# A change to a kernel

A Trainium2 kernel in raw Bass. Each change is traced through the code before it is run; then its result is given, and at the end why.

## The reference

~~~python
import numpy as np
import jax
import jax.numpy as jnp
def _softmax(x, axis=-1):
    return jax.nn.softmax(x, axis=axis)
def _gelu(x):
    return jax.nn.gelu(x, approximate=True)
def _silu(x):
    return jax.nn.silu(x)
def _sigmoid(x):
    return jax.nn.sigmoid(x)
def _layernorm(x, axis=-1, eps=1e-05):
    m = jnp.mean(x, axis=axis, keepdims=True)
    v = jnp.var(x, axis=axis, keepdims=True)
    return (x - m) / jnp.sqrt(v + eps)
def _scatter_add(tgt, idx, src, axis=0):
    return tgt.at[idx].add(src)
def _segment_sum(src, seg, n):
    return jax.ops.segment_sum(src, seg, n)
kernel_name = 'mk_adj_resnorm_d2_adj_r2_045291'
def setup_inputs(seed: int=0):
    np.random.seed(seed)
    _w = jnp.asarray
    def _rec_inputs():
        import jax
        import jax.numpy as jnp
        _gk = jax.random.key(seed)
        x = -8.776e-05 + 1 * jax.random.normal(jax.random.fold_in(_gk, 1), (10000, 128), jnp.float32)
        _a = jax.random.bernoulli(jax.random.fold_in(_gk, 2), 0.0002, (10000, 10000))
        _a = jnp.logical_or(_a, jnp.eye(10000, dtype=bool))
        _af = _a.astype(jnp.float32)
        _af = _af * jax.random.uniform(jax.random.fold_in(_gk, 3), (10000, 10000), jnp.float32, 0.05, 1)
        adj = _af
        return (x, adj)
    x, adj = _rec_inputs()
    def _L0_gnn_setup():
        import jax, jax.numpy as jnp
        import numpy as np
        N_USER = 10000
        N_ITEM = 10000
        HID = 128
        key = jax.random.key(seed)
        k1, k2, k3, k4, k5, k6, k7 = jax.random.split(key, 7)
        scale = 1.0 / np.sqrt(HID)
        return {'user_feat': jax.random.normal(k1, (N_USER, HID), dtype=jnp.float32), 'item_feat': jax.random.normal(k2, (N_ITEM, HID), dtype=jnp.float32), 'adj': jax.random.uniform(k3, (N_USER, N_ITEM), dtype=jnp.float32), 'W_item': jax.random.uniform(k4, (HID, HID), dtype=jnp.float32, minval=-scale, maxval=scale), 'b_item': jax.random.uniform(k5, (HID,), dtype=jnp.float32, minval=-scale, maxval=scale), 'W_user': jax.random.uniform(k6, (HID, HID), dtype=jnp.float32, minval=-scale, maxval=scale), 'b_user': jax.random.uniform(k7, (HID,), dtype=jnp.float32, minval=-scale, maxval=scale)}
    _L0_gnn_all = _L0_gnn_setup()
    _L0_gnn_in = {k: v for k, v in _L0_gnn_all.items() if k in ('item_feat', 'W_item', 'b_item', 'W_user', 'b_user')}
    del _L0_gnn_all
    def _L1_gnn_setup():
        import jax, jax.numpy as jnp
        import numpy as np
        N = 4096
        F_IN = 128
        F_OUT = 128
        key = jax.random.key(seed)
        k1, k2, k3 = jax.random.split(key, 3)
        H = jax.random.normal(k1, (N, F_IN), dtype=jnp.float32)
        A_tilde = jax.random.uniform(k2, (N, N), dtype=jnp.float32)
        limit = np.sqrt(6.0 / (F_IN + F_OUT)).astype(np.float32)
        W = jax.random.uniform(k3, (F_IN, F_OUT), dtype=jnp.float32, minval=-limit, maxval=limit)
        return {'H': H, 'A_tilde': A_tilde, 'W': W}
    _L1_gnn_all = _L1_gnn_setup()
    _L1_gnn_in = {k: v for k, v in _L1_gnn_all.items() if k in ('W',)}
    del _L1_gnn_all
    return {'x': x, 'adj': adj, 'L0_gnn_item_feat': _L0_gnn_in['item_feat'], 'L0_gnn_W_item': _L0_gnn_in['W_item'], 'L0_gnn_b_item': _L0_gnn_in['b_item'], 'L0_gnn_W_user': _L0_gnn_in['W_user'], 'L0_gnn_b_user': _L0_gnn_in['b_user'], 'L1_gnn_W': _L1_gnn_in['W']}
def reference(x, adj, L0_gnn_item_feat, L0_gnn_W_item, L0_gnn_b_item, L0_gnn_W_user, L0_gnn_b_user, L1_gnn_W):
    import jax
    import jax.numpy as jnp
    def _L0_gnn_ref(user_feat, item_feat, adj, W_item, b_item, W_user, b_user):
        import jax, jax.numpy as jnp
        import numpy as np
        N_USER = 10000
        N_ITEM = 10000
        HID = 128
        h = item_feat @ W_item.T + b_item
        b = user_feat @ W_user.T + b_user
        return jax.nn.relu(adj @ h + b)
    def _L1_gnn_ref(H, A_tilde, W):
        import jax, jax.numpy as jnp
        import numpy as np
        N = 4096
        F_IN = 128
        F_OUT = 128
        d_inv_sqrt = jnp.sum(A_tilde, axis=1) ** (-0.5)
        A_norm = d_inv_sqrt[:, None] * A_tilde * d_inv_sqrt[None, :]
        H_next = A_norm @ H @ W
        return jax.nn.relu(H_next)
    x = _layernorm(x + _L0_gnn_ref(x, L0_gnn_item_feat, adj, L0_gnn_W_item, L0_gnn_b_item, L0_gnn_W_user, L0_gnn_b_user), axis=-1)
    x = _layernorm(x + _L1_gnn_ref(x, adj, L1_gnn_W), axis=-1)
    return x
_drawn_inputs = setup_inputs
def setup_inputs(seed=0):
    import zlib
    import numpy as np
    out = dict(_drawn_inputs(seed))
    spreads = {}
    factors = {}
    for name, (base, spread) in spreads.items():
        noise = np.random.default_rng([zlib.crc32(name.encode()), seed]).standard_normal(out[name].shape)
        drawn = base * np.exp(spread * noise) if base else spread * noise
        out[name] = jnp.asarray(drawn.astype(out[name].dtype))
    for name, factor in factors.items():
        out[name] = (out[name] * factor).astype(out[name].dtype)
    return out
~~~

## The kernel

This version passes the check below. Parts that the changes do not touch are left out, as marked.

~~~python
from contextlib import ExitStack
import concourse.bass as bass
from concourse import mybir
P = 128
F32 = mybir.dt.float32
BF16 = mybir.dt.bfloat16
U32 = mybir.dt.uint32
I32 = mybir.dt.int32
ALU = mybir.AluOpType
ACT = mybir.ActivationFunctionType
AX_X = mybir.AxisListType.X
EPS = 1e-5
GROUP = 4
NB = 20
PIECES = 4
SLOTS = 16
CH = 3
RING = 4
# ... lines 19 to 22 left out
def gnn_kernel(nc, x, adj, item, W_item, b_item, W_user, b_user, W1, out):
    N, D = x.shape
    assert D == P
    NT = -(-N // P)
    TAIL0 = N - P
    NFULL = N // P
    REST = N - NFULL * P
    PAIRS = (NT - 1) // 2
    assert NT == 2 * PAIRS + 1 and 0 < REST
    C = D + 1
    CW = N // NB
    HALF = CW // 2
    BPP = NB // PIECES
    PW = N // PIECES
    NE = CH * P
    OWN = (CH - 1) * P
    GROUPS = -(-NT // GROUP)
    RING2 = 2 * GROUP
    NF = 2 + SLOTS
    assert CW * NB == N and NB % PIECES == 0 and NB <= 24 and CW <= 512
    x1_dram = nc.dram_tensor("x1_scratch", (N, D), F32, kind="Internal").ap()
    y_dram = nc.dram_tensor("y_scratch", (N, D), F32, kind="Internal").ap()
    adj_flat = adj.rearrange("a (b o) -> (a b) o", o=1)
    with ExitStack() as ctx:
# ... lines 47 to 50 left out
        def sem(name):
            return ctx.enter_context(nc.semaphore(name))
        adj_rows = [sb(f"adj_rows{b}", [P, N]) for b in range(2)]
        feat = sb("feat", [P, NT, C])
        xall = feat[:, :, 0:D]
        signs = [sb(f"signs{p}", [P, PW], BF16) for p in range(PIECES)]
        sgn = [sb(f"sgn{b}", [P, PIECES]) for b in range(2)]
        pow2 = sb("pow2", [P, NB, P], BF16)
        ident = sb("ident", [P, P])
        before = sb("before", [P, P])
# ... lines 61 to 78 left out
        sgnsum = sb("sgnsum", [P, 1])
        bad = sb("bad", [P, 1])
# ... lines 81 to 85 left out
        code = sb("code", [P, CH])
        col = sb("col", [P, CH])
        jix = [sb(f"jix{b}", [P, CH], U32) for b in range(RING)]
        rel = [sb(f"rel{b}", [P, CH], U32) for b in range(RING)]
        vix = [sb(f"vix{b}", [P, CH], U32) for b in range(RING)]
        tile_base = [sb(f"tile_base{b}", [P, CH], U32) for b in range(RING)]
# ... lines 92 to 100 left out
        rall = sb("rall", [P, NT * CH])
        vall = sb("vall", [P, NT * CH])
        valid = sb("valid", [P, NT * CH])
        vraw = [sb(f"vraw{b}", [P, CH]) for b in range(RING)]
        G = [sb(f"G{b}", [P, CH + 1, P]) for b in range(RING)]
        M = [sb(f"M{b}", [P, CH + 1, P]) for b in range(2)]
        diag = sb("diag", [P, NT])
        row_key = sb("row_key", [P, NT])
        all_found = sb("all_found", [P, 1])
        listed = sb("listed", [P, 1])
# ... lines 111 to 121 left out
        dinv = sb("dinv", [P, NT])
# ... lines 123 to 131 left out
        psM = bank[0:2]
# ... lines 133 to 135 left out
        psF4 = psF[:, 0:CH * NF].rearrange("p (q f) -> p q f", f=NF)
        s_zero = sem("zeros_set")
# ... lines 138 to 140 left out
        s_x = sem("x_landed")
        s_wT = sem("weights_transposed")
        s_wTc = sem("weightsT_copied")
        s_adj = [[sem(f"adj_landed{b}{p}") for p in range(PIECES)] for b in range(2)]
        s_sign = [sem(f"signs_written{p}") for p in range(PIECES)]
        s_fold = [sem(f"signs_folded{p}") for p in range(PIECES)]
        s_mread = [sem(f"masks_read{b}") for b in range(2)]
        s_find = sem("find_steps")
        s_codes = sem("row_codes_ready")
        s_small = sem("offsets_ready")
        s_ent = sem("entry_steps")
# ... lines 152 to 157 stand in the diff
        s_own = [sem(f"own_rows_landed{b}") for b in range(RING)]
        s_diag = sem("diagonal_landed")
        s_val = sem("values_masked")
        s_M = sem("scatter_ready")
        s_xs = sem("x_tile_copied")
        s_xt = sem("x_transposed")
        s_xTc = sem("xT_copied")
# ... lines 165 to 172 left out
        s_yst = [sem(f"y_stored{b}") for b in range(2)]
# ... lines 174 to 179 left out
        s2_G = [sem(f"y_rows_gathered{b}") for b in range(RING)]
        s2_own = [sem(f"own_y_rows_landed{b}") for b in range(RING)]
# ... lines 182 to 193 left out
        s2_ost = [sem(f"out_stored{b}") for b in range(2)]
        GB = 4
        widths = [P] * NFULL + [REST]
        groups = [list(range(g, min(g + GB, NT))) for g in range(0, NT, GB)]
# ... lines 198 to 201 left out
        blkT = [G[b][:, :, :].rearrange("p a b -> p (a b)") for b in range(2)]
# ... lines 203 to 217 left out
        L = [dict(
            adj=[sem(f"d_adj_landed{l}{b}") for b in range(2)],
# ... lines 220 to 233 left out
        def tiles(eng, body):
            for b in range(2):
                body(b, 0, b, b * P)
            with eng.Fori(1, PAIRS) as k:
                for b in range(2):
                    body(2 * k + b, k, b, k * (2 * P) + b * P)
            body(NT - 1, PAIRS, 0, TAIL0)
        def stage(k, b, lag):
# ... lines 242 to 249 stand in the diff
            kk = k + (b - lag) // RING2
            p = (b - lag) % RING2
            return RING2 * kk + p, 2 * kk + p // RING, p % RING, 4 * kk + p // 2, p % 2, kk, p // GROUP
        def iterations(eng, body, lag, ring=RING):
            head = -(-lag // ring)
            for i in range(head * ring):
                body(i // ring, i % ring)
            with eng.Fori(head, NT // ring) as k:
                for b in range(ring):
# ... lines 259 to 275 stand in the diff
            sp.dma_start(W1sb[:, :], W1).then_inc(s_w, 16)
            sp.wait_ge(s_const, NCONST)
            sp.dma_start(bias2[0:1, 0:D], b_item.rearrange("(a n) -> a n", a=1)).then_inc(s_w, 16)
            sp.dma_start(bias2[1:2, 0:D], b_user.rearrange("(a n) -> a n", a=1)).then_inc(s_w, 16)
# ... lines 280 to 290 stand in the diff
                sp.wait_ge(s_yst[0], 16 * (PAIRS + 1))
                sp.wait_ge(s_yst[1], 16 * PAIRS)
                def own_y(k, b):
# ... lines 294 to 300 stand in the diff
                sp.dma_start(iv, item[0:NFULL * P, :].rearrange("(b p) d -> p b d", p=P)).then_inc(d_item, 16)
                sp.dma_start(adj_rows[0][0:REST, 0:D], item[NFULL * P:N, :]).then_inc(d_item, 16)
                for l in range(2):
                    S = L[l]
                    if l == 0:
                        sp.wait_ge(d_it, NT)
                    else:
                        for b, n in ((0, PAIRS + 1), (1, PAIRS)):
                            sp.wait_ge(d_yst[b], 16 * n)
                            sp.wait_ge(d_x1st[b], 16 * n)
                        sp.dma_start(feat[:, 0:NFULL, 0:D],
                                     y_dram[0:NFULL * P, :].rearrange("(b p) d -> p b d", p=P)).then_inc(d_y2, 16)
                        sp.dma_start(feat[0:REST, NFULL, 0:D], y_dram[NFULL * P:N, :]).then_inc(d_y2, 16)
                    def tile(t, k, b, r0):
                        sp.wait_ge(S["tile"][b], k)
                        sp.dma_start(adj_rows[b][:, :], adj[bass.ds(r0, P), :]).then_inc(S["adj"][b], 16)
                        src = x if l == 0 else x1_dram
                        sp.dma_start(xin[b], src[bass.ds(r0, P), :]).then_inc(S["xin"][b], 16)
                    tiles(sp, tile)
        @block.gpsimd
        def _(pool):
            pool.memset(ident[:, :], 0.0).then_inc(s_zero, 1)
            pool.memset(shift[:, :], 0.0).then_inc(s_zero, 1)
# ... lines 324 to 329 stand in the diff
            for b in range(RING):
                pool.memset(tile_base[b][:, :], b * P * N).then_inc(s_zero, 1)
            pool.iota(iota_i[:, :], [[1, NE]], base=0, channel_multiplier=0).then_inc(s_zero, 1)
            pool.wait_ge(s_zero, NZERO)
            pool.affine_select(out=ident[:, :], in_=ident[:, :], compare_op=ALU.not_equal, fill=1.0,
                               base=0, pattern=[[-1, P]], channel_multiplier=1).then_inc(s_const, 1)
            pool.affine_select(out=shift[:, :], in_=shift[:, :], compare_op=ALU.not_equal, fill=1.0,
                               base=1, pattern=[[-1, P]], channel_multiplier=1).then_inc(s_const, 1)
            pool.affine_select(out=before[:, :], in_=before[:, :], compare_op=ALU.is_gt, fill=0.0,
                               base=0, pattern=[[1, P]], channel_multiplier=-1).then_inc(s_const, 1)
# ... lines 340 to 359 stand in the diff
                    for q in range(CH):
                        pool.indirect_dma_start(vraw[pp][:, q:q + 1], None, adj_flat,
                                                bass.IndirectOffsetOnAxis(ap=vix[pp][:, q:q + 1], axis=0)
                                                ).then_inc(s_vg[pp], 16)
                    for q in range(CH):
                        pool.indirect_dma_start(G[pp][:, q, :], None, item,
                                                bass.IndirectOffsetOnAxis(ap=jix[pp][:, q:q + 1], axis=0)
# ... lines 367 to 370 left out
            with pool.If(faults == 0):
                pool.wait_ge(s_yst[0], 16 * (PAIRS + 1))
                pool.wait_ge(s_yst[1], 16 * PAIRS)
                def gather_y(k, b):
                    t, _, pp, _, _, _, g2 = stage2(k, b, 0)
                    if live(t):
                        pool.wait_ge(s2_agg, t - (RING - 1) if not isinstance(t, int) else max(t - (RING - 1), 0))
                        pool.wait_ge(s2_jix, t + 1)
                        pool.wait_ge(s2_turn, t)
                        pool.tensor_tensor(vix[pp][:, :], ring_step[:, :], ring_step[:, :], ALU.add).then_inc(s2_turn, 1)
                        if pp == 0:
                            pool.indirect_dma_start(Gs[g2][:, :], None, y_dram,
                                                    bass.IndirectOffsetOnAxis(ap=jixs[g2][:, 0:1], axis=0)
                                                    ).then_inc(s2_Gs[g2], 16)
                        for q in range(CH - 1):
                            pool.indirect_dma_start(G[pp][:, q, :], None, y_dram,
                                                    bass.IndirectOffsetOnAxis(ap=jix[pp][:, q:q + 1], axis=0)
                                                    ).then_inc(s2_G[pp], 16)
                iterations(pool, gather_y, LAG2, RING2)
            with pool.Else():
                pool.wait_ge(s_yst[0], 16 * (PAIRS + 1))
                pool.wait_ge(s_yst[1], 16 * PAIRS)
                pool.memset(feat[:, :, D:C], 1.0).then_inc(d_ones, 1)
                def store1(t, k, b, r0):
                    pool.wait_ge(L[0]["tile"][b], k + 1)
                    if r0 is TAIL0:
                        pool.wait_ge(d_x1st[1], 16 * PAIRS)
                        pool.wait_ge(d_yst[1], 16 * PAIRS)
                    pool.dma_start(x1_dram[bass.ds(r0, P), :], x1d[b]).then_inc(d_x1st[b], 16)
                    pool.dma_start(y_dram[bass.ds(r0, P), :], y[b][:, :]).then_inc(d_yst[b], 16)
                tiles(pool, store1)
                def store2(t, k, b, r0):
                    pool.wait_ge(L[1]["tile"][b], k + 1)
                    if r0 is TAIL0:
                        pool.wait_ge(d_ost[1], 16 * PAIRS)
                    pool.dma_start(out[bass.ds(r0, P), :], x1d[b]).then_inc(d_ost[b], 16)
                tiles(pool, store2)
                pool.wait_ge(d_ost[0], 16 * (PAIRS + 1))
                pool.wait_ge(d_ost[1], 16 * PAIRS)
        @block.tensor
        def _(pe):
            pe.wait_ge(s_w, 80)
            pe.wait_ge(s_const, NCONST)
            for i, ps_w in enumerate((psX, psZ)):
                nc.tensor.transpose(ps_w[:, 0:P], w_raw[:, i, :], ident[:, :]).then_inc(s_wT, 1)
# ... lines 416 to 426 stand in the diff
                t0, _, _, k0, p0 = stage(k, b, 0)
                t2, _, _, _, p2_2 = stage(k, b, 2)
                t, kk, pp, c2, p2 = stage(k, b, 5)
                if live(t2):
                    pe.wait_ge(s_codes, t2 + 1)
                    nc.tensor.matmul(psS[:, 0:1], before[:, :], rowcodes[p2_2][:, 0:1], start=True, stop=True)
                    nc.tensor.matmul(psS[:, 1:2], shift[:, :], rowcodes[p2_2][:, 0:1], start=True, stop=True)
# ... lines 434 to 439 left out
                if live(t2):
                    pe.wait_ge(s_steps, t2 + 1)
                    for q in range(CH):
                        last = nc.tensor.matmul(psF4[:, q, :], steps_m[:, q * P:(q + 1) * P], fields[p2_2][:, :],
                                                start=True, stop=True)
                    last.then_inc(s_fld, 1)
                if live(t):
# ... lines 447 to 449 left out
                    pe.wait_ge(s_own[pp], 16 * (kk + 1))
                    pe.wait_ge(s_G[pp], 16 * CH * (kk + 1))
                    for q in range(CH + 1):
                        nc.tensor.matmul(psA[:, 0:P], G[pp][:, q, :], M[p2][:, q, :],
                                         start=(q == 0), stop=(q == CH))
                    for q in range(CH + 1):
                        last = nc.tensor.matmul(psA[0:1, P:2 * P], ones_col[:, :], M[p2][:, q, :],
                                                start=(q == 0), stop=(q == CH))
                    last.then_inc(s_agg, 1)
# ... lines 459 to 470 left out
            nc.tensor.matmul(psS[0:1, 0:1], bad[:, :], ones_col[:, :], start=True, stop=True).then_inc(s_flagp, 1)
            pe.wait_ge(s_flag, 1)
            faults = pe.value_load(flag[0:1, 0:1], min_val=0, max_val=1 << 20)
            with pe.If(faults == 0):
                def body2(k, b):
                    t, kk, pp, c2, p2, kg, g2 = stage2(k, b, 4)
                    if live(t):
# ... lines 478 to 481 left out
                        pe.wait_ge(s2_own[pp], 16 * (kk + 1))
                        pe.wait_ge(s2_aggc, t - 1 if not isinstance(t, int) else max(t - 1, 0))
                        rows = [G[pp][:, q, :] for q in range(CH - 1)] + [Gs[g2][:, :], G[pp][:, CH, :]]
                        for q in range(CH + 1):
                            last = nc.tensor.matmul(psA2[p2][:, 0:P], rows[q], M[p2][:, q, :],
                                                    start=(q == 0), stop=(q == CH))
                        last.then_inc(s2_agg, 1)
                    t, kk, pp, c2, p2 = stage2(k, b, 5)[0:5]
                    if live(t):
                        pe.wait_ge(s2_aggc, t + 1)
                        pe.wait_ge(s2_var, t - 1 if not isinstance(t, int) else max(t - 1, 0))
# ... lines 493 to 495 left out
            with pe.Else():
# ... lines 497 to 499 left out
                def h_block(b, src, w):
                    pe.wait_ge(d_itc, b)
                    nc.tensor.transpose(psM[0][:, 0:w], src, ident[0:w, 0:w]).then_inc(d_it, 1)
# ... lines 503 to 506 left out
                for b in range(NFULL):
                    h_block(b, adj_rows[1][:, b * D:(b + 1) * D], P)
                h_block(NFULL, adj_rows[0][0:REST, 0:D], REST)
                pe.wait_ge(d_hc, NT)
                for l in range(2):
# ... lines 512 to 514 left out
                    def tile(t, k, b, r0):
                        pe.wait_ge(S["adj"][b], 16 * (k + 1))
# ... lines 517 to 519 left out
                        def transposes(g):
                            e = g % 2
                            pe.wait_ge(S["cp"][e], t * HG + g // 2)
                            for i, c in enumerate(groups[g]):
                                w = widths[c]
                                last = nc.tensor.transpose(psM[e][0:w, i * P:(i + 1) * P],
                                                           adj_rows[b][:, c * P:c * P + w], ident[:, :])
                            last.then_inc(S["tr"][e], 1)
                        def products(g):
# ... lines 529 to 532 left out
                            for i, c in enumerate(groups[g]):
                                w = widths[c]
                                last = nc.tensor.matmul(psZ[:, 0:C], blkT[e][0:w, i * P:(i + 1) * P], feat[0:w, c, :],
                                                        start=(c == 0), stop=(l == 1 and c == NT - 1))
                            last.then_inc(S["mm"][e], 1)
# ... lines 538 to 545 left out
                            nc.tensor.matmul(psZ[:, 0:D], pick[:, 1, :], bias2[:, 0:D], start=False, stop=True).then_inc(S["acc"], 1)
                        else:
                            pe.wait_ge(S["steps"], t * 5 + 1)
                            nc.tensor.transpose(psX[:, 0:P], zs[:, :], ident[:, :]).then_inc(S["xt"], 1)
                            pe.wait_ge(S["xtc"], t + 1)
                            nc.tensor.matmul(psW[:, 0:D], xT[:, :], W1sb[:, :], start=True, stop=True).then_inc(S["zm"], 1)
                    tiles(pe, tile)
# ... lines 553 to 569 stand in the diff
                nc.scalar.copy(dst[:, :], ps_w[:, 0:P]).then_inc(s_wTc, 1)
            def body(k, b):
                t0, _, _, k0, p0 = stage(k, b, 0)
                first = isinstance(t0, int) and t0 == 0
                if live(t0) and not first:
                    sign(t0, k0, p0, (0, 1))
                t, kk, pp, c2, p2 = stage(k, b, 5)
                if live(t):
                    if isinstance(t, int) and t == 0:
                        act.wait_ge(s_x, 32)
                    act.wait_ge(s_wTc, 2)
                    act.wait_ge(s_xt, t)
                    nc.scalar.copy(xs[:, :], xall[:, t, :]).then_inc(s_xs, 1)
# ... lines 583 to 591 left out
                if live(t0) and not first:
                    sign(t0, k0, p0, (3,))
                t, kk, pp, c2, p2 = stage(k, b, 6)
                if live(t):
                    act.wait_ge(s_ep2, t - 1 if not isinstance(t, int) else max(t - 1, 0))
                    act.wait_ge(s_var, t + 1)
                    nc.scalar.activation(sq[p2][:, :], mv[p2][:, 1:3], ACT.Sqrt).then_inc(s_std, 1)
# ... lines 599 to 611 stand in the diff
            act.wait_ge(s_flag, 1)
            faults = act.value_load(flag[0:1, 0:1], min_val=0, max_val=1 << 20)
            with act.If(faults == 0):
                def body2(k, b):
                    t, kk, pp, c2, p2 = stage2(k, b, 2)[0:5]
                    if live(t):
                        act.wait_ge(s2_agg, t - 1 if not isinstance(t, int) else max(t - 1, 0))
                        nc.scalar.activation(M[p2][:, CH, :], ident[:, :], ACT.Copy,
                                             scale=diag[:, bass.ds(t, 1)]).then_inc(s2_diag, 1)
                    t, kk, pp, c2, p2 = stage2(k, b, 4)[0:5]
                    if live(t):
                        act.wait_ge(s2_z, t - 1 if not isinstance(t, int) else max(t - 1, 0))
                        act.wait_ge(s2_agg, t + 1)
                        nc.scalar.copy(aggT2[p2][:, :], psA2[p2][:, 0:P]).then_inc(s2_aggc, 1)
# ... lines 626 to 634 stand in the diff
                        act.wait_ge(s2_var, t + 1)
                        nc.scalar.activation(sq[p2][:, 0:1], mv[p2][:, 1:2], ACT.Sqrt).then_inc(s2_std, 1)
                iterations(act, body2, LAG2, RING2)
                act.wait_ge(s2_ost[0], 16 * (PAIRS + 1))
                act.wait_ge(s2_ost[1], 16 * PAIRS)
            with act.Else():
                for b in range(NT):
# ... lines 642 to 644 left out
                    nc.scalar.copy(xT[:, 0:w], psM[0][:, 0:w]).then_inc(d_itc, 1)
                for l in range(2):
                    S = L[l]
                    def tile(t, k, b, r0):
# ... lines 649 to 654 left out
                        for g in range(0, NG, 2):
                            act.wait_ge(S["tr"][0], t * HG + g // 2 + 1)
                            act.wait_ge(S["mm"][0], t * HG + g // 2)
                            nc.scalar.copy(blkT[0], psM[0][:, :]).then_inc(S["cp"][0], 1)
# ... lines 659 to 665 left out
        def _(dve):
            def linker(semaphore, base):
                n = [base]
                def link(ins):
                    ins.then_inc(semaphore, 1)
                    n[0] = n[0] + 1
                    dve.wait_ge(semaphore, n[0])
                return link
            dve.wait_ge(s_zero, NZERO)
            dve.wait_ge(s_const, NCONST)
            dve.wait_ge(s_diag, 32)
            nc.vector.memset(bad[:, :], 0.0)
            nc.vector.memset(most[:, :], 0.0)
            nc.vector.memset(spill[0][:, :], 0.0)
            nc.vector.memset(jall[:, NT * CH:], 0.0)
            nc.vector.tensor_copy(entry_pos[:, :], entry_no[:, :])
            nc.vector.memset(halves[:, 0:8], -float(127 * CW - 1))
            nc.vector.memset(halves[:, 8:16], -float(127 * CW - 1 - HALF))
            nc.vector.tensor_copy(iota_e[:, :], iota_i[:, :]).then_inc(s_cst2, 1)
            nc.vector.tensor_tensor(delta[:, :], ident[:, :], shift[:, :], ALU.subtract).then_inc(s_cst2, 1)
            for blk in range(NB):
                last = nc.vector.tensor_scalar(pow2[:, blk, :], ident[:, :], float(2 ** blk), None, ALU.mult)
            last.then_inc(s_cst2, 1)
            for b in range(2):
                last = nc.vector.tensor_scalar(fields[b][:, 0:1], entry_no[:, 0:1], 1.0, None, ALU.min)
            last.then_inc(s_cst2, 1)
# ... lines 692 to 697 stand in the diff
                nc.vector.max(top[p2][:, 0:8], m[:, 0:HALF])
                link(nc.vector.max(top[p2][:, 8:16], m[:, HALF:CW]))
                nc.vector.tensor_scalar(masks3[:, 0, :], top[p2][:, :], 0.0, None, ALU.max)
                nc.vector.max_index(cidx[:, 0:8], top[p2][:, 0:8], m[:, 0:HALF])
                nc.vector.max_index(cidx[:, 8:16], top[p2][:, 8:16], m[:, HALF:CW]).then_inc(s_mread[p2], 1)
                dve.wait_ge(s_mread[p2], c2 + 1)
                for lv in range(2):
                    link(nc.vector.tensor_scalar(high[:, :].bitcast(I32), masks3[:, lv, :].bitcast(I32), EXP_MASK,
                                                 None, ALU.bitwise_and))
                    link(nc.vector.tensor_tensor(masks3[:, lv + 1, :], masks3[:, lv, :], high[:, :], ALU.subtract))
                link(nc.vector.tensor_scalar(expo[:, :, :], masks3[:, :, :].bitcast(I32), 23, None,
                                             ALU.logical_shift_right))
                link(nc.vector.tensor_tensor(cbase[:, :], cidx[:, :], halves[:, :], ALU.add))
                link(nc.vector.scalar_tensor_tensor(out=keys[:, :, :], in0=expo[:, :, :], scalar=float(CW),
                                                    in1=cbase[:, :].unsqueeze(1).to_broadcast([P, 3, SLOTS]),
                                                    op0=ALU.mult, op1=ALU.add))
                link(nc.vector.tensor_scalar(junk48[:, :, :], keys[:, :, :], 0.0, None, ALU.is_gt, ALU.add,
                                             accum_out=all_found[:, :]))
                link(nc.vector.scalar_tensor_tensor(out=keys[:, :, :], in0=keys[:, :, :],
                                                    scalar=row_key[:, bass.ds(t, 1)], in1=keys[:, :, :],
                                                    op0=ALU.not_equal, op1=ALU.mult))
                nc.vector.tensor_reduce(sgnsum[:, :], sgn[p2][:, :], AX_X, ALU.add)
                link(nc.vector.max(picked[:, 0:8], keys[:, :, :]))
                nc.vector.tensor_scalar(rowcodes[p2][:, 1:9], picked[:, 0:8], 0.0, None, ALU.max)
                link(nc.vector.match_replace(keys2[:, :, :], picked[:, 0:8], keys[:, :, :], LOW))
                nc.vector.scalar_tensor_tensor(out=bad[:, :], in0=lowest[:, :], scalar=0.0, in1=bad[:, :],
                                               op0=ALU.is_lt, op1=ALU.add)
                link(nc.vector.max(picked[:, 8:16], keys2[:, :, :]))
# ... lines 726 to 733 stand in the diff
                link(nc.vector.scalar_tensor_tensor(out=bad[:, :], in0=listed[:, :], scalar=all_found[:, :],
                                                    in1=bad[:, :], op0=ALU.not_equal, op1=ALU.add))
            def scatter(t, kk, pp, c2, p2):
                dve.wait_ge(s_vg[pp], 16 * CH * (kk + 1))
                nc.vector.tensor_tensor(vall[:, bass.ds(t * CH, CH)], vraw[pp][:, :],
                                        valid[:, bass.ds(t * CH, CH)], ALU.mult).then_inc(s_val, 1)
                dve.wait_ge(s_val, t + 1)
                dve.wait_ge(s_agg, t - 1 if not isinstance(t, int) else max(t - 1, 0))
                nc.vector.tensor_scalar(M[p2][:, CH, :], ident[:, :], diag[:, bass.ds(t, 1)], None, ALU.mult)
                for q in range(CH):
                    last = nc.vector.tensor_scalar(M[p2][:, q, :], iota_e[:, 0:P], rall[:, bass.ds(t * CH + q, 1)],
                                                   vall[:, bass.ds(t * CH + q, 1)], ALU.is_equal, ALU.mult)
                last.then_inc(s_M, 1)
            def row_steps(t, kk, pp, c2, p2):
                link = linker(s_ent, t * 10)
# ... lines 749 to 756 left out
                link(nc.vector.tensor_scalar(over[:, :], psS[:, NF:NF + 1], -float(OWN), 0.0, ALU.add, ALU.max))
                link(nc.vector.tensor_tensor(spill[pp + 1][:, :], spill[pp][:, :], over[:, :], ALU.add))
                link(nc.vector.tensor_tensor(most[:, :], most[:, :], spill[pp + 1][:, :], ALU.max))
            def entries(t, kk, pp, c2, p2):
                link = linker(s_ent, t * 10 + 3)
                dve.wait_ge(s_fld, t + 1)
                link(nc.vector.tensor_tensor(slot[:, :], entry_pos[:, :], psF4[:, :, 1], ALU.subtract))
                link(nc.vector.tensor_tensor(hit[:, :, :], slot[:, :].unsqueeze(2).to_broadcast([P, CH, SLOTS]),
                                             iota_e[:, 0:SLOTS].unsqueeze(1).to_broadcast([P, CH, SLOTS]),
                                             ALU.is_equal))
                link(nc.vector.tensor_tensor(hit[:, :, :], hit[:, :, :], psF4[:, :, 2:NF], ALU.mult))
                link(nc.vector.tensor_reduce(code[:, :], hit[:, :, :], AX_X, ALU.add))
                link(nc.vector.scalar_tensor_tensor(out=code[:, CH - 1:CH], in0=entry_pos[:, CH - 1:CH],
                                                    scalar=float(OWN), in1=code[:, CH - 1:CH],
                                                    op0=ALU.is_ge, op1=ALU.mult))
                link(nc.vector.tensor_scalar(col[:, :], code[:, :], -1.0, 0.0, ALU.add, ALU.max))
                nc.vector.tensor_scalar(valid[:, bass.ds(t * CH, CH)], code[:, :], 1.0, None, ALU.min)
                nc.vector.tensor_copy(rall[:, bass.ds(t * CH, CH)], psF4[:, :, 0])
# ... lines 775 to 781 stand in the diff
                link = linker(s_ep1, t * 3)
                dve.wait_ge(s_z, t + 1)
                link(nc.vector.scalar_tensor_tensor(out=res[p2][:, :], in0=psZ[:, 0:D], scalar=0.0,
                                                    in1=xall[:, t, :], op0=ALU.max, op1=ALU.add))
                link(nc.vector.bn_stats(stats[:, :], res[p2][:, :]))
                nc.vector.tensor_copy(mv[p2][:, 2:3], psZ[:, D:C])
                link(nc.vector.bn_aggr(mv[p2][:, 0:2], stats[:, :]))
                nc.vector.tensor_scalar_add(mv[p2][:, 1:2], mv[p2][:, 1:2], EPS).then_inc(s_var, 1)
            def norm(t, kk, pp, c2, p2):
                link = linker(s_fin2, t * 2)
                dve.wait_ge(s_std, t + 1)
                link(nc.vector.reciprocal(rs[p2][:, :], sq[p2][:, :]))
                nc.vector.tensor_copy(dinv[:, bass.ds(t, 1)], rs[p2][:, 1:2]).then_inc(s_ep2, 1)
                link(nc.vector.tensor_scalar(xall[:, t, :], res[p2][:, :], mv[p2][:, 0:1], rs[p2][:, 0:1],
                                             ALU.subtract, ALU.mult))
                dve.wait_ge(s_yst[p2], 16 * c2)
                nc.vector.tensor_scalar(y[p2][:, :], xall[:, t, :], rs[p2][:, 1:2], None, ALU.mult).then_inc(s_y[p2], 1)
# ... lines 799 to 814 left out
            nc.vector.scalar_tensor_tensor(out=bad[:, :], in0=most[:, :], scalar=float(P), in1=bad[:, :],
                                           op0=ALU.is_gt, op1=ALU.add).then_inc(s_fin, 1)
# ... lines 817 to 820 left out
            with dve.If(faults == 0):
                dve.wait_ge(s_yst[0], 16 * (PAIRS + 1))
                dve.wait_ge(s_yst[1], 16 * PAIRS)
                nc.vector.tensor_reduce(jshared[:, :], jall[:, :].rearrange("p (g j q) -> p g q j", j=GROUP,
                                                                            q=CH)[:, :, CH - 1, :],
                                        AX_X, ALU.add).then_inc(s2_prep, 1)
                dve.wait_ge(s2_prep, 1)
                def body2(k, b):
                    t, kk, pp, c2, p2, kg, g2 = stage2(k, b, 0)
                    if live(t):
                        if pp == 0:
                            dve.wait_ge(s2_Gs[g2], 16 * kg)
                            nc.vector.tensor_copy(jixs[g2][:, :], jshared[:, bass.ds(t // GROUP if isinstance(t, int)
                                                                                     else 2 * kg + g2, 1)])
                        dve.wait_ge(s2_G[pp], 16 * (CH - 1) * kk)
                        nc.vector.tensor_copy(jix[pp][:, 0:CH - 1],
                                              jall[:, bass.ds(t * CH, CH - 1)]).then_inc(s2_jix, 1)
# ... lines 838 to 840 left out
                    def scatter2(q):
                        if live(t):
                            if q == 0:
                                dve.wait_ge(s2_agg, t - 1 if not isinstance(t, int) else max(t - 1, 0))
                            ins = nc.vector.tensor_scalar(M[p2][:, q, :], iota_e[:, 0:P],
                                                          rall[:, bass.ds(t * CH + q, 1)],
                                                          vall[:, bass.ds(t * CH + q, 1)], ALU.is_equal, ALU.mult)
                            if q == CH - 1:
                                ins.then_inc(s2_M, 1)
                    if live(r):
                        dve.wait_ge(s2_z, r + 1)
                        nc.vector.tensor_scalar(zs[:, :], psZ2[r2][:, 0:D], dinv[:, bass.ds(r, 1)], 0.0,
                                                ALU.mult, ALU.max).then_inc(s2_ep1, 1)
                    scatter2(0)
                    if live(r):
                        dve.wait_ge(s2_ep1, r * 4 + 1)
                        nc.vector.tensor_tensor(res[r2][:, :], xall[:, r, :], zs[:, :], ALU.add).then_inc(s2_ep1, 1)
# ... lines 858 to 864 left out
                    if live(n):
                        dve.wait_ge(s2_ost[n2], 16 * nc2)
# ... lines 867 to 878 left out
            with dve.Else():
                dve.wait_ge(s_yst[0], 16 * (PAIRS + 1))
                dve.wait_ge(s_yst[1], 16 * PAIRS)
                for i in range(2):
                    last = nc.vector.tensor_copy(pick[:, i, :], ident[0:2, i:i + 1].to_broadcast([2, P]))
                last.then_inc(d_sel, 1)
                for b in range(NT):
# ... lines 886 to 888 left out
                for l in range(2):
                    S = L[l]
                    if l == 1:
                        dve.wait_ge(d_x1st[0], 16 * (PAIRS + 1))
                        dve.wait_ge(d_x1st[1], 16 * PAIRS)
                    def tile(t, k, b, r0):
                        for g in range(1, NG, 2):
                            dve.wait_ge(S["tr"][1], t * HG + g // 2 + 1)
                            dve.wait_ge(S["mm"][1], t * HG + g // 2)
                            nc.vector.tensor_copy(blkT[1], psM[1][:, :]).then_inc(S["cp"][1], 1)
# ... lines 899 to 903 left out
                        if l == 0:
                            dve.wait_ge(S["acc"], t + 1)
                            chain(nc.vector.scalar_tensor_tensor(out=resd, in0=psZ[:, 0:D], scalar=0.0,
                                                                 in1=xin[b], op0=ALU.max, op1=ALU.add))
                        else:
                            dve.wait_ge(S["mm"][1], (t + 1) * HG)
                            chain(nc.vector.tensor_scalar(zs[:, :], psZ[:, 0:D], dinv[:, bass.ds(t, 1)], None, ALU.mult))
                            dve.wait_ge(S["zm"], t + 1)
                            dve.wait_ge(S["xin"][b], 16 * (k + 1))
                            chain(nc.vector.scalar_tensor_tensor(out=resd, in0=psW[:, 0:D], scalar=0.0,
                                                                 in1=xin[b], op0=ALU.max, op1=ALU.add))
# ... lines 915 to 923 left out
                        if l == 0:
                            dve.wait_ge(d_x1st[b], 16 * k)
                            dve.wait_ge(d_yst[b], 16 * k)
                            nc.vector.tensor_copy(dinv[:, bass.ds(t, 1)], rs[0][:, 1:2])
# ... lines 928 to 936 left out
_INS = ['x', 'adj', 'L0_gnn_item_feat', 'L0_gnn_W_item', 'L0_gnn_b_item', 'L0_gnn_W_user', 'L0_gnn_b_user', 'L1_gnn_W']
# ... lines 938 to 955 left out
~~~

## The check

Each version is built for the chip and then run in the instruction-level simulator with its race detector on. The run must end, and the outputs must be finite and agree with the reference within bounds. A version can fail by a data race, a semaphore race, a deadlock, NaN or inf, wrong values, a read of memory that it has not written, or a refusal by the build. The simulator fills memory that was never written with NaN and refuses most reads of bytes that still belong to an earlier tile. The race detector takes semaphore waits and drains, with what follows from them, as order. Queue order serves between TensorE's matmuls and transposes, except in the row-tile case below; on another engine it does not order a compute instruction's write after an earlier compute instruction's read, whatever the distance. It also counts as data races, when nothing orders them, two engines on one PSUM bank and 32-partition quadrant, reads included; two matmuls from different row tiles of one tiling mode into one bank and quadrant; and two Pool instructions in which different Q7 cores both read or both write the same 16 partitions, the cores being counted from each operand's start partition. A wait on an engine's compute instruction covers its earlier compute instructions. Most reads of SBUF or PSUM bytes last written under another tensor's name are refused, padding included.

## Change 1, to the kernel above

~~~diff
--- before.py
+++ after.py
@@ -152,6 +152,7 @@
         s_steps = sem("row_steps_ready")
         s_fld = sem("entry_fields_ready")
         s_idx = sem("indices_ready")
+        s_last = sem("last_tile_rows_bounded")
         s_vix = sem("value_indices_ready")
         s_vg = [sem(f"values_gathered{b}") for b in range(RING)]
         s_G = [sem(f"rows_gathered{b}") for b in range(RING)]
@@ -242,8 +243,10 @@
             kk = k + (b - lag) // RING
             pp = (b - lag) % RING
             return RING * kk + pp, kk, pp, 2 * kk + pp // 2, pp % 2
-        def row0(t):
-            return min(t * P, TAIL0) if isinstance(t, int) else t * P
+        def rows(t):
+            return bass.ds(t * P, height(t))
+        def height(t):
+            return REST if isinstance(t, int) and t == NT - 1 else P
         def live(t):
             return not isinstance(t, int) or 0 <= t < NT
         def stage2(k, b, lag):
@@ -259,17 +262,17 @@
                     body(k, b)
             for i in range(NT // ring * ring, NT + lag):
                 body(i // ring, i % ring)
-        NZERO = 9 + RING
+        NZERO = 11 + RING
         NCONST = 6
         NCST2 = 4
         block = ctx.enter_context(nc.Block())
         @block.sync
         def _(sp):
-            def load(k, b, r0):
+            def load(k, b, r0, n=P):
                 for p in range(PIECES):
                     sp.wait_ge(s_sign[p], 2 * k + b - 1 if not isinstance(k, int) or k else 0)
-                    sp.dma_start(adj_rows[b][:, p * PW:(p + 1) * PW],
-                                 adj[bass.ds(r0, P), p * PW:(p + 1) * PW]).then_inc(s_adj[b][p], 16)
+                    sp.dma_start(adj_rows[b][0:n, p * PW:(p + 1) * PW],
+                                 adj[bass.ds(r0, n), p * PW:(p + 1) * PW]).then_inc(s_adj[b][p], 16)
             load(0, 0, 0)
             sp.dma_start(w_raw[:, 0, :], W_item).then_inc(s_w, 16)
             sp.dma_start(w_raw[:, 1, :], W_user).then_inc(s_w, 16)
@@ -280,11 +283,11 @@
             load(0, 1, P)
             sp.dma_start(xall[:, 0:NFULL, :],
                          x[0:NFULL * P, :].rearrange("(b p) d -> p b d", p=P)).then_inc(s_x, 16)
-            sp.dma_start(xall[:, NFULL, :], x[TAIL0:N, :]).then_inc(s_x, 16)
+            sp.dma_start(xall[0:REST, NFULL, :], x[NFULL * P:N, :]).then_inc(s_x, 16)
             with sp.Fori(1, PAIRS) as k:
                 for b in range(2):
                     load(k, b, k * (2 * P) + b * P)
-            load(PAIRS, 0, TAIL0)
+            load(PAIRS, 0, NFULL * P, REST)
             sp.wait_ge(s_flag, 1)
             faults = sp.value_load(flag[0:1, 0:1], min_val=0, max_val=1 << 20)
             with sp.If(faults == 0):
@@ -294,7 +297,7 @@
                     t, kk, pp = stage2(k, b, 0)[0:3]
                     if live(t):
                         sp.wait_ge(s2_agg, t - (RING - 1) if not isinstance(t, int) else max(t - (RING - 1), 0))
-                        sp.dma_start(G[pp][:, CH, :], y_dram[bass.ds(row0(t), P), :]).then_inc(s2_own[pp], 16)
+                        sp.dma_start(G[pp][0:height(t), CH, :], y_dram[rows(t), :]).then_inc(s2_own[pp], 16)
                 iterations(sp, own_y, LAG2, RING2)
             with sp.Else():
                 iv = adj_rows[1][:, 0:NFULL * D].rearrange("p (b d) -> p b d", d=D)
@@ -324,6 +327,8 @@
             pool.memset(before[:, :], 1.0).then_inc(s_zero, 1)
             pool.memset(ones_col[:, :], 1.0).then_inc(s_zero, 1)
             pool.memset(ones_m[:, :], 1.0).then_inc(s_zero, 1)
+            pool.memset(diag[:, NFULL:NT], 0.0).then_inc(s_zero, 1)
+            pool.memset(xall[:, NFULL, :], 0.0).then_inc(s_zero, 1)
             pool.memset(rs2[:, :], 1.0).then_inc(s_zero, 1)
             pool.memset(bias2[:, :], 0.0).then_inc(s_zero, 1)
             pool.memset(ring_step[:, :], RING * P * N).then_inc(s_zero, 1)
@@ -340,20 +345,15 @@
             pool.memset(bias2[0:1, D:C], 1.0).then_inc(s_const, 1)
             pool.iota(entry_no[:, :], [[P, CH]], base=0, channel_multiplier=1,
                       allow_small_or_imprecise_dtypes=True).then_inc(s_const, 1)
-            pool.iota(row_key[:, 0:NFULL], [[P, NFULL]], base=1, channel_multiplier=1,
-                      allow_small_or_imprecise_dtypes=True)
-            pool.iota(row_key[:, NFULL:NT], [[P, 1]], base=TAIL0 + 1, channel_multiplier=1,
+            pool.iota(row_key[:, :], [[P, NT]], base=1, channel_multiplier=1,
                       allow_small_or_imprecise_dtypes=True).then_inc(s_const, 1)
             def gather(k, b):
                 t, kk, pp, c2, p2 = stage(k, b, 2)
                 if live(t):
                     pool.wait_ge(s_val, t - (RING - 1) if not isinstance(t, int) else max(t - (RING - 1), 0))
                     pool.wait_ge(s_idx, t + 1)
-                    if isinstance(t, int) and t == NT - 1:
-                        pool.memset(tile_base[pp][:, :], TAIL0 * N).then_inc(s_vix, 1)
-                        pool.wait_ge(s_vix, 2 * t + 1)
                     pool.tensor_tensor(vix[pp][:, :], rel[pp][:, :], tile_base[pp][:, :], ALU.add).then_inc(s_vix, 1)
-                    pool.wait_ge(s_vix, 2 * t + (2 if isinstance(t, int) and t == NT - 1 else 1))
+                    pool.wait_ge(s_vix, 2 * t + 1)
                     pool.wait_ge(s_agg, t - (RING - 1) if not isinstance(t, int) else max(t - (RING - 1), 0))
                     pool.tensor_tensor(tile_base[pp][:, :], tile_base[pp][:, :], ring_step[:, :],
                                        ALU.add).then_inc(s_vix, 1)
@@ -416,11 +416,12 @@
             pe.wait_ge(s_wTc, 2)
             pe.wait_ge(s_cst2, NCST2)
             def fold(t, pp, pieces):
+                n = height(t)
                 for p in pieces:
                     pe.wait_ge(s_sign[p], t + 1)
                     for j in range(BPP):
                         blk = p * BPP + j
-                        last = nc.tensor.matmul(psM[pp][:, 0:CW], pow2[:, blk, :], signs[p][:, j * CW:(j + 1) * CW],
+                        last = nc.tensor.matmul(psM[pp][:, 0:CW], pow2[0:n, blk, :], signs[p][0:n, j * CW:(j + 1) * CW],
                                                 start=(blk == 0), stop=(blk == NB - 1))
                     last.then_inc(s_fold[p], 1)
             def body(k, b):
@@ -553,17 +554,19 @@
         @block.scalar
         def _(act):
             def sign(t, k, b, pieces):
+                n = height(t)
                 for p in pieces:
                     act.wait_ge(s_adj[b][p], 16 * (k + 1))
                     if p == 0:
                         act.wait_ge(s_codes, t - 1 if not isinstance(t, int) else max(t - 1, 0))
                     act.wait_ge(s_fold[p], t)
-                    nc.scalar.activation(signs[p][:, :], adj_rows[b][:, p * PW:(p + 1) * PW], ACT.Sign,
-                                         accum_out=sgn[b][:, p:p + 1]).then_inc(s_sign[p], 1)
+                    nc.scalar.activation(signs[p][0:n, :], adj_rows[b][0:n, p * PW:(p + 1) * PW], ACT.Sign,
+                                         accum_out=sgn[b][0:n, p:p + 1]).then_inc(s_sign[p], 1)
             diag_view = adj_flat[0:(NFULL * P - 1) * (N + 1) + 1:N + 1, :].rearrange("(t p) o -> p (t o)", p=P)
             act.dma_start(diag[:, 0:NFULL], diag_view, allow_slow_non_contiguous=True).then_inc(s_diag, 16)
-            tail_view = adj_flat[TAIL0 * (N + 1):(N - 1) * (N + 1) + 1:N + 1, :]
-            act.dma_start(diag[:, NFULL:NT], tail_view, allow_slow_non_contiguous=True).then_inc(s_diag, 16)
+            tail_view = adj_flat[NFULL * P * (N + 1):(N - 1) * (N + 1) + 1:N + 1, :]
+            act.wait_ge(s_zero, NZERO)
+            act.dma_start(diag[0:REST, NFULL:NT], tail_view, allow_slow_non_contiguous=True).then_inc(s_diag, 16)
             sign(0, 0, 0, range(PIECES))
             for i, (dst, ps_w) in enumerate(((WiT, psX), (WuT, psZ))):
                 act.wait_ge(s_wT, i + 1)
@@ -599,13 +602,11 @@
                 t, kk, pp, c2, p2 = stage(k, b, 2)
                 if live(t):
                     act.wait_ge(s_agg, t - (RING - 1) if not isinstance(t, int) else max(t - (RING - 1), 0))
-                    act.dma_start(G[pp][:, CH, :], item[bass.ds(row0(t), P), :]).then_inc(s_own[pp], 16)
+                    act.dma_start(G[pp][0:height(t), CH, :], item[rows(t), :]).then_inc(s_own[pp], 16)
                 t, kk, pp, c2, p2 = stage(k, b, 7)
                 if live(t):
                     act.wait_ge(s_y[p2], c2 + 1)
-                    if isinstance(t, int) and t == NT - 1:
-                        act.wait_ge(s_yst[1], 16 * PAIRS)
-                    act.dma_start(y_dram[bass.ds(row0(t), P), :], y[p2][:, :]).then_inc(s_yst[p2], 16)
+                    act.dma_start(y_dram[rows(t), :], y[p2][0:height(t), :]).then_inc(s_yst[p2], 16)
             iterations(act, body, LAG)
             act.wait_ge(s_yst[0], 16 * (PAIRS + 1))
             act.wait_ge(s_yst[1], 16 * PAIRS)
@@ -626,9 +627,7 @@
                     t, kk, pp, c2, p2 = stage2(k, b, 7)[0:5]
                     if live(t):
                         act.wait_ge(s2_o[p2], c2 + 1)
-                        if isinstance(t, int) and t == NT - 1:
-                            act.wait_ge(s2_ost[1], 16 * PAIRS)
-                        act.dma_start(out[bass.ds(row0(t), P), :], y[p2][:, :]).then_inc(s2_ost[p2], 16)
+                        act.dma_start(out[rows(t), :], y[p2][0:height(t), :]).then_inc(s2_ost[p2], 16)
                     t, kk, pp, c2, p2 = stage2(k, b, 5)[0:5]
                     if live(t):
                         act.wait_ge(s2_n, t - 1 if not isinstance(t, int) else max(t - 1, 0))
@@ -692,6 +691,7 @@
             dve.wait_ge(s_cst2, NCST2)
             def find(t, kk, pp, c2, p2):
                 link = linker(s_find, t * 16)
+                n = height(t)
                 m = psM[p2][:, 0:CW]
                 dve.wait_ge(s_fold[PIECES - 1], t + 1)
                 nc.vector.tensor_reduce(lowest[:, :], m, AX_X, ALU.min)
@@ -726,8 +726,8 @@
                 nc.vector.tensor_scalar(rowcodes[p2][:, 9:1 + SLOTS], picked[:, 8:16], 0.0, None, ALU.max)
                 nc.vector.tensor_scalar(junk16[:, :], picked[:, :], 0.0, None, ALU.is_gt, ALU.add,
                                         accum_out=rowcodes[p2][:, 0:1]).then_inc(s_codes, 1)
-                link(nc.vector.scalar_tensor_tensor(out=bad[:, :], in0=sgnsum[:, :], scalar=all_found[:, :],
-                                                    in1=bad[:, :], op0=ALU.not_equal, op1=ALU.add))
+                link(nc.vector.scalar_tensor_tensor(out=bad[0:n, :], in0=sgnsum[0:n, :], scalar=all_found[0:n, :],
+                                                    in1=bad[0:n, :], op0=ALU.not_equal, op1=ALU.add))
                 dve.wait_ge(s_codes, t + 1)
                 link(nc.vector.scalar_tensor_tensor(out=listed[:, :], in0=diag[:, bass.ds(t, 1)], scalar=0.0,
                                                     in1=rowcodes[p2][:, 0:1], op0=ALU.is_gt, op1=ALU.add))
@@ -775,7 +775,14 @@
                 nc.vector.tensor_copy(jall[:, bass.ds(t * CH, CH)], col[:, :])
                 dve.wait_ge(s_G[pp], 16 * CH * kk)
                 link(nc.vector.tensor_copy(jix[pp][:, :], col[:, :]))
-                nc.vector.scalar_tensor_tensor(out=rel[pp][:, :], in0=psF4[:, :, 0], scalar=float(N),
+                entry_row = psF4[:, :, 0]
+                if height(t) < P:
+                    dve.wait_ge(s_ent, t * 10 + 10)
+                    entry_row = code[:, :]
+                    nc.vector.tensor_scalar(code[:, :], psF4[:, :, 0], float(REST - 1), None,
+                                            ALU.min).then_inc(s_last, 1)
+                    dve.wait_ge(s_last, 1)
+                nc.vector.scalar_tensor_tensor(out=rel[pp][:, :], in0=entry_row, scalar=float(N),
                                                in1=col[:, :], op0=ALU.mult, op1=ALU.add).then_inc(s_idx, 1)
                 dve.wait_ge(s_idx, t + 1)
             def residual(t, kk, pp, c2, p2):
~~~

### Trace

1. Hunks in order, with N=10000, NT=79, NFULL=78, REST=16, PAIRS=39.
 - New semaphore `s_last`.
 - `row0` becomes `rows`/`height`: tile 78 covers rows 9984 to 9999, height 16.
 - `NZERO` 13 to 15. `load` takes a height n.
 - `xall` tail load goes to partitions 0:16. Last adjacency load has 16 rows.
 - `own_y` loads `G[pp][0:height(t), CH, :]`.
 - Two memsets: `diag[:, 78:79]` and `xall[:, 78, :]`.
 - One `row_key` iota. Tail memset of `tile_base` and its `s_vix` count removed.
 - `fold` and `sign` restricted to 0:n. `diag` tail DMA goes to 0:16, after a wait on `s_zero`.
 - Own rows, y and out stores shortened; two waits on stores removed.
 - `find` updates `bad[0:n]` from the sign sum. `entries` clamps the row index through `code`.

2. `s_zero`: the increments are ident, shift, before, ones_col, ones_m, diag, xall, rs2, bias2, ring_step, four `tile_base`, and `iota_i`. That is 15 = 11 + 4. For `s_const`, the first removed iota had no increment and the merged one has one, so 6 stands.

3. Does either memset race its DMA? ScalarE does `act.wait_ge(s_zero, NZERO)` before the diag tail DMA. SP passed `sp.wait_ge(s_const, NCONST)` before the xall tail DMA, and Pool raised `s_const` only after its own `s_zero` wait. Both are ordered, and Pool waits on nothing of ScalarE or SP there, so no cycle forms.

4. Where does `height` see 78? `iterations` has Fori up to 79//4=19 exclusive, so lag 0 reaches t=75 at most. Tiles 76 to 78 come from the static tail, and larger lags push them further into it. With ring 8 the loop stops at i=71. Thus t=78 is always an int. In a middle trip t is symbolic and the height is 128.

5. Loads: `load(39, 0, 9984, 16)` waits for `s_sign[p]` at 77, which tile 76 supplies. ScalarE reads only rows 0:16. PE reads `pow2[0:16, blk, :]` and `signs[p][0:16, ...]`, so K=16 and M=128. The output still covers 128 PSUM partitions. `pow2` is diagonal, so rows 16 to 127 become exact zeros, and start/stop are unchanged. Both operands begin at partition 0, so no other row tile is introduced.

6. `find` at t=78, rows 16 and up: top values are 0 and exponents 0. `halves` is about -63499 or -63249, and cidx is below 500, so keys are negative. `all_found` is 0 and rowcodes are 0. `sgn[0]` holds tile 76's values there, but the comparison covers `bad[0:n]`. `listed` is 0 (diag zero) plus 0, equal to `all_found`. No fault is raised for these rows, so the fast branch stays.

7. `entries`: rows 16 to 127 all start at the total, so padding entries get row 127. Would the value index leave `adj_flat`? `ALU.min` with 15 bounds it: 78·128·10000 + 15·10000 + 9999 = 99999999, the last element. `tile_base[2]` starts at 2·P·N and receives 19 additions of 4·P·N before t=78, giving 99840000. The Trainium skill gives an exact wrapping add for 32-bit integers on GPSIMD ("GPSIMD Engine Reference").

8. `code` is overwritten after `valid` and `col` read it. The `jix` copy is linked later than both, and that wait covers earlier instructions. The links are 3 in `row_steps` and 7 here, so `t*10 + 10` = 790 is met. `s_last` is raised once, then waited at 1, before `rel` reads `code`. This closes.

9. `s_vix`: two increments per tile now hold at t=78 too. The index add brings 157 = 2·78+1, and the gathers wait for it. The base add follows. No printed line waits for a larger count.

10. Own rows: `G[2][16:128, CH, :]` keeps tile 74's rows, since 78 and 74 share ring slot 2. They are finite and under the same name. `M[p2][:, CH, :]` is `ident` times `diag[:, 78]`, zero in those rows, so the products are 0. In pass 2 the slot holds y rows of tile 74, again finite. Stores of tile 78 touch rows 9984 to 9999 only, so the removed waits for the overlap with tile 77 are no longer needed. The counts 16·40 and 16·39 still match.

11. What does the epilogue compute for partitions 16 to 127 of tile 78? All 128 are still processed. Their M columns are zero: real entries name rows 0 to 15, padding entries have `valid` 0 (row 127's codes are 0), and diag is 0. Thus `psA[0:1, P:2*P]`, filled by `ones_col` against M, is 0 at columns 16 to 127. `bias2` is zeroed, with 1.0 at `bias2[0:1, D:C]`, so column D of `psZ` carries this row sum. The copy into `rs2` and the matmul into `psZ` are left out. The printed use as degree in `mv[p2][:, 2:3]` fixes what column D means.

12. Is the zero degree guarded? `residual` does `nc.vector.tensor_copy(mv[p2][:, 2:3], psZ[:, D:C])`. EPS is added to `mv[p2][:, 1:2]` alone. ScalarE takes `ACT.Sqrt` of `mv[p2][:, 1:3]`, so column 2 gives 0. Then `norm` runs `nc.vector.reciprocal(rs[p2][:, :], sq[p2][:, :])` over all 128 partitions: 1/0 is inf in `rs[0][16:128, 1]`. Before the change tile 78 held 128 real rows with positive diagonals, so this could not occur.

13. Does it spread? `dinv[16:128, 78]` becomes inf. `y[0][16:128]` becomes `xall` times inf, that is ±inf. The store takes `y[p2][0:height(t), :]`, so `y_dram` stays finite. In pass 2 `psZ2` is 0 in these rows and is multiplied by `dinv`, giving 0·inf = NaN, then max with 0. The out store again takes 16 rows. The vector operations stay per partition, so the written output rows appear finite and correct.

14. Layernorm of those rows in pass 1: x is 0 and the result is relu of the user bias plus zero, with variance plus EPS positive. Only the degree column is singular.

15. Weighing: counts, bounds, ordering and stale reads close. The riskiest spot is the reciprocal of the empty rows' degree. It produces inf on every schedule, in instruction results on the way, though masked from DRAM. The forecast is that this inf is what stops the run, first in `norm` at t=78. The remaining doubt is whether an inf confined to unstored partitions is counted.

Verdict before the run: it produces NaN or inf (chance of passing: 27 in 100).

### Result

The version produced NaN or inf.

~~~text
NonfiniteError: rs0 has 112 nonfinite elements, 87.5%
~~~

## Trying a fix

Step 12 found it. `rs0` is `rs[0]`, tile 78's buffer; the 112 elements are partitions 16 to 127, whose zero degree `reciprocal` turns into inf. The 87.5% is 112 of 128, which fits a read of the one column `rs[p2][:, 1:2]`.

~~~diff
--- before.py
+++ after.py
@@ -798,5 +798,6 @@
                 link = linker(s_fin2, t * 2)
                 dve.wait_ge(s_std, t + 1)
-                link(nc.vector.reciprocal(rs[p2][:, :], sq[p2][:, :]))
+                n = height(t)
+                link(nc.vector.reciprocal(rs[p2][0:n, :], sq[p2][0:n, :]))
                 nc.vector.tensor_copy(dinv[:, bass.ds(t, 1)], rs[p2][:, 1:2]).then_inc(s_ep2, 1)
                 link(nc.vector.tensor_scalar(xall[:, t, :], res[p2][:, :], mv[p2][:, 0:1], rs[p2][:, 0:1],
~~~

At tile 78 only partitions 0 to 15 are inverted. The other 112 keep the finite, positive values that tile 76 put into `rs[0]`, so `dinv`, `xall` and `y` stay finite and the unstored rows change no output. In pass 2 zero times a finite `dinv` is zero. The link count stays two per tile, and all other tiles keep height 128. The remaining risk is a fault in pass 2, in left-out lines or in the removed waits, that the inf hid. Chance of passing: 85 in 100.

The patched version passed the check.

The run confirms that inverting only `height(t)` rows removes the inf and that pass 2 brings no second failure in the check; the patched version was not run on a chip. It cures the fault at its source, adds no order and gives up no part of the change. Partitions 16 to 127 of `rs[0]` now hold tile 76's values, which are harmless there but stand for no row of tile 78. The printed lines show no other reciprocal that needs the bound.

## Why change 1 failed

The deciding rule comes from the check and its message: a nonfinite float value on the way fails the run once an instruction such as this `tensor_copy` reads it, even if it is never stored. Before the change, tile 78 covered the 128 real rows from `TAIL0`, each with a positive diagonal, so no degree was zero. On a chip, the printed stores `y[p2][0:height(t), :]` and the per-partition vector work keep the inf out of DRAM, so only the checker objects, as far as the printed lines show.

The trace in hindsight. The forecast was right, and steps 12 and 13 decide it. The recount agrees with 99999999 for the largest value index, 790 for `s_ent` and 157 for `s_vix`. Steps 7, 11 and 14 rest partly on left-out lines: how `steps_m` is built, the copy into `rs2`, and the matmuls into `psZ`. The result settles the doubt left in step 15: inf in partitions that are never stored does count. The failing run stopped before the later NaN of step 13; the patched version has finite `dinv` in those rows and so lacks it.

To carry over. When an overlapping last tile is replaced by a short one while the epilogue still covers all partitions, follow the filler of the empty rows into each reciprocal or root, and give it a safe value there or limit the operation to the real rows.
